# A change to a kernel

A Trainium2 kernel in Tile. Each change is traced through the code before it is run; then its result is given, and at the end why.

## The kernel

This version passes the check below. Parts that the changes do not touch are left out, as marked.

~~~python
from contextlib import ExitStack
import concourse.bass as bass
import concourse.tile as tile
from concourse import mybir
from concourse.bass import ds
from concourse._compat import with_exitstack
from concourse.masks import make_identity
F32 = mybir.dt.float32
I32 = mybir.dt.int32
AF = mybir.ActivationFunctionType
OP = mybir.AluOpType
AX = mybir.AxisListType
ENG = mybir.EngineType
P = 128
EPS = 1e-5
class _Kernel:
    def __init__(self, ctx, tc, a, out):
        self.ctx, self.tc, self.nc, self.a, self.out = ctx, tc, tc.nc, a, out
        self.N, self.D = a["x"].shape
        self.E = a["src"].shape[0]
        self.NT = -(-self.N // P)
        self.NP = self.NT * P
        self.EC = -(-self.E // P)
        self.NB = self.NT + 1
        self.GRP = 7
        et = (P * self.EC + self.NB * (P - 1)) // P
        self.ET = -(-et // self.GRP) * self.GRP
        self.main = ctx.enter_context(tc.tile_pool(name="main", bufs=1))
        self.work = ctx.enter_context(tc.tile_pool(name="work", bufs=2))
        self.psum = ctx.enter_context(
            tc.tile_pool(name="psum", bufs=1, space=bass.MemoryType.PSUM)
        )
        self.dram = ctx.enter_context(
            tc.tile_pool(name="dram", bufs=1, space=bass.MemoryType.DRAM)
        )
    def ps_a(self, name):
        return self.psum.tile([P, 1024], F32, tag="A", name=name, bufs=2)
    def ps_b(self, name):
        return self.psum.tile([P, 512], F32, tag="B", name=name, bufs=4)
    def row_bcast(self, dst, src, n, offset=0):
        ap = bass.AP(tensor=src.tensor, offset=src.offset + offset, ap=[[0, P], [1, n]])
        self.nc.sync.dma_start(dst, ap)
    def load_values(self, row, engine, most):
        loads, values = self.nc.values_load_multi_w_load_instructions(
            row, engines=[engine], min_val=0, max_val=most,
            skip_runtime_bounds_check_because="the row is clamped", bass_reorder=False,
        )
        for ins in loads:
            self.tc.keep_in_program_order(ins)
        return values
    def constants(self):
        nc, c = self.nc, self.main
        self.ident = c.tile([P, P], F32, name="ident")
        make_identity(nc, self.ident)
        self.ones = c.tile([P, P], F32, name="ones")
        nc.vector.memset(self.ones, 1.0)
        self.before = c.tile([P, P], F32, name="before")
# ... lines 58 to 61 left out
        self.eps = c.tile([P, 1], F32, name="eps")
        nc.vector.memset(self.eps, EPS)
        assert self.ET <= 512
        iota_i = self.work.tile([P, 512], I32, name="iota_i", bufs=1)
        nc.gpsimd.iota(iota_i, pattern=[[1, 512]], base=0, channel_multiplier=0)
        self.iota = c.tile([P, 512], F32, name="iota")
        nc.vector.tensor_copy(self.iota, iota_i)
        self.norow = c.tile([P, 1], F32, name="norow")
# ... lines 70 to 73 left out
    def load_x(self):
        nc, NT = self.nc, self.NT
        self.x = self.main.tile([P, NT, self.D], F32, name="x")
        full = self.N // P
        nc.gpsimd.memset(self.x[:, NT - 1, :], 0.0)
        xr = self.a["x"][0 : full * P, :].rearrange("(t p) d -> p t d", p=P)
        for t in range(0, full, 6):
            e = min(full, t + 6)
            nc.sync.dma_start(self.x[:, t:e, :], xr[:, t:e, :])
        if full < NT:
            nc.sync.dma_start(self.x[: self.N - full * P, NT - 1, :], self.a["x"][full * P :, :])
    def layer_norm(self, name):
        nc, NT = self.nc, self.NT
        mv = self.work.tile([P, NT, 2], F32, name="ln_mv", bufs=1)
        for t in range(NT):
            st = self.work.tile([P, 6], F32, name="ln_st", bufs=4)
            nc.vector.bn_stats(st, self.x[:, t, :])
            nc.vector.bn_aggr(mv[:, t, :], st)
        rs = self.work.tile([P, NT], F32, name="ln_rs", bufs=1)
        nc.scalar.activation(rs, mv[:, :, 1], AF.Sqrt, bias=self.eps)
        nc.vector.reciprocal(rs, rs)
        xn = self.main.tile([P, NT, self.D], F32, tag="xn", name=name)
# ... lines 96 to 101 left out
    def transposed(self, src, n, name, evac=None):
        nc, c = self.nc, n // P
        pt = self.ps_b(f"ps_{name}")
        for i in range(c):
            nc.tensor.transpose(pt[:, i * P : (i + 1) * P], src[:, i * P : (i + 1) * P], self.ident)
        dst = self.work.tile([P, c, P], F32, tag=f"T{c}", name=name, bufs=3)
        (evac or nc.scalar.copy)(dst.rearrange("p c q -> p (c q)"), pt[:, :n])
        return dst
    def ranked(self, pool, key, nb, cols, tiles, name):
        nc = self.nc
        cum = pool.tile([P, nb, cols], F32, name=f"{name}_cum")
        cnt = pool.tile([P, nb], F32, name=f"{name}_cnt")
        for b in range(nb):
            nc.vector.tensor_tensor_scan(
                cum[:, b, :], self.ones_row[:, :cols], key(b), 0.0, op0=OP.mult, op1=OP.add
            )
        nc.vector.tensor_copy(cnt, cum[:, :, cols - 1])
        ps = self.ps_b(f"{name}_ps")
        nc.tensor.matmul(ps[:, :nb], self.before, cnt, start=True, stop=True)
        ps2 = self.ps_b(f"{name}_ps2")
        nc.tensor.matmul(ps2[:, :nb], self.ones, cnt, start=True, stop=True)
        n_i = pool.tile([P, nb], I32, name=f"{name}_ni")
        nc.vector.tensor_scalar(n_i, ps2[:, :nb], float(P - 1), None, op0=OP.add)
        nc.vector.tensor_scalar(n_i, n_i, 7, None, op0=OP.logical_shift_right)
        n_f = pool.tile([P, nb], F32, name=f"{name}_nf")
        nc.vector.tensor_copy(n_f, n_i)
        end = pool.tile([P, nb], F32, name=f"{name}_end")
        nc.vector.tensor_tensor_scan(
            end, self.ones_row[:, :nb], n_f, 0.0, op0=OP.mult, op1=OP.add
        )
        base = pool.tile([P, nb], F32, name=f"{name}_base")
        nc.vector.tensor_sub(base, end, n_f)
        nc.vector.tensor_scalar(base, base, float(P), -1.0, op0=OP.mult, op1=OP.add)
        nc.vector.tensor_add(base, base, ps[:, :nb])
        for b in range(nb):
            nc.scalar.activation(
                cum[:, b, :], cum[:, b, :], AF.Identity, bias=base[:, b : b + 1]
            )
        bk = pool.tile([1, tiles], F32, name=f"{name}_bk")
        nc.vector.memset(bk, 0.0)
        for b in range(nb - 1):
            nc.vector.scalar_tensor_tensor(
                bk, self.iota[0:1, :tiles], end[0:1, b : b + 1], bk, op0=OP.is_ge, op1=OP.add
            )
        return cum, bk
    def split_position(self, pool, pos, cols, tiles, name):
        nc = self.nc
        pi = pool.tile([P, cols], I32, name=f"{name}_pi")
        nc.vector.tensor_copy(pi, pos)
        lo = pool.tile([P, cols], I32, name=f"{name}_lo")
        nc.vector.tensor_scalar(lo, pi, P - 1, None, op0=OP.bitwise_and)
        hi = pool.tile([P, cols], I32, name=f"{name}_hi")
        nc.vector.tensor_scalar(hi, pi, 7, None, op0=OP.logical_shift_right)
        return pi, lo, hi
    def load_edges(self, dst, src, pad):
        nc, EC = self.nc, self.EC
        rows, rest = divmod(self.E, EC)
        nc.gpsimd.memset(dst, pad)
        done = 0
        for n in (96, rows - 96):
            nc.sync.dma_start(
                dst[done : done + n, :],
                src[done * EC : (done + n) * EC].rearrange("(p t) -> p t", t=EC),
            )
            done += n
        if rest:
            nc.sync.dma_start(
                dst[rows : rows + 1, :rest], src[rows * EC : self.E].rearrange("(p t) -> p t", p=1)
            )
    def edge_table(self, name):
        nc, ET = self.nc, self.ET
        tab = self.dram.tile([P * ET, 3], F32, name=f"{name}_tab")
        with self.tc.tile_pool(name=f"{name}_init", bufs=1) as pool:
            z = pool.tile([P, ET, 3], F32, name=f"{name}_z")
            nc.gpsimd.memset(z, 0.0)
            nc.gpsimd.memset(z[:, :, 1], -1.0)
            nc.sync.dma_start(tab.rearrange("(p k) c -> p k c", p=P), z)
        return tab
    def sort_edges(self, name, seg, other, value, value_dtype, tab):
        nc, tc, EC, NB, ET = self.nc, self.tc, self.EC, self.NB, self.ET
        rec = self.main.tile([P, EC, 3], F32, tag="rec", name=f"{name}_rec")
        to = self.main.tile([P, EC], I32, tag="to", name=f"{name}_to")
        bucket = self.main.tile([1, ET // self.GRP, 8], I32, tag="bucket", name=f"{name}_bucket")
        with tc.tile_pool(name=f"{name}_sort", bufs=1) as pool:
            seg_i = pool.tile([P, EC], I32, name=f"{name}_seg")
            self.load_edges(seg_i, seg, self.NP)
            oth_i = pool.tile([P, EC], I32, name=f"{name}_oth")
            self.load_edges(oth_i, other, 0)
            val = pool.tile([P, EC], value_dtype, name=f"{name}_val")
            self.load_edges(val, value, 0)
            part = pool.tile([P, EC], I32, name=f"{name}_part")
            nc.vector.tensor_scalar(part, seg_i, P - 1, None, op0=OP.bitwise_and)
            nc.vector.tensor_copy(rec.bitcast(I32)[:, :, 0], oth_i)
            nc.vector.tensor_copy(rec[:, :, 1], part)
            nc.vector.tensor_copy(rec[:, :, 2], val)
            nc.vector.tensor_scalar(part, seg_i, 7, None, op0=OP.logical_shift_right)
            bf = pool.tile([P, EC], F32, name=f"{name}_bf")
            nc.vector.tensor_copy(bf, part)
            def key(b):
                oh = pool.tile([P, EC], F32, name=f"{name}_oh", bufs=2)
                nc.vector.tensor_scalar(oh, bf, float(b), None, op0=OP.is_equal)
                return oh
            cum, bk = self.ranked(pool, key, NB, EC, ET, name)
            pos = pool.tile([P, EC], F32, name=f"{name}_pos")
            nc.vector.memset(pos, 0.0)
            for b in range(NB):
                nc.vector.scalar_tensor_tensor(
                    cum[:, b, :], bf, float(b), cum[:, b, :], op0=OP.is_equal, op1=OP.mult
                )
                nc.vector.tensor_add(pos, pos, cum[:, b, :])
            _, lo, hi = self.split_position(pool, pos, EC, ET, name)
            nc.vector.scalar_tensor_tensor(to, lo, float(ET), hi, op0=OP.mult, op1=OP.add)
            nc.vector.memset(bucket, 0)
            nc.vector.tensor_copy(
                bucket[:, :, : self.GRP], bk.rearrange("o (g j) -> o g j", j=self.GRP)
            )
        sent = []
        def send(t):
            s = nc.gpsimd.indirect_dma_start(
                out=tab, out_offset=bass.IndirectOffsetOnAxis(ap=to[:, t : t + 1], axis=0),
                in_=rec[:, t, :], in_offset=None,
            )
            if sent:
                tc.declare_no_dep(s.ins, group=f"{name}_sent", reason="records of other edges")
            tc.add_to_no_dep_group(f"{name}_sent", s.ins)
            sent.append(s)
        def load():
            srt = self.main.tile([P, ET, 3], F32, tag="srt", name=f"{name}_srt")
            ld = nc.sync.dma_start(srt, tab.rearrange("(p k) c -> p k c", p=P))
            for s in sent:
                tc.add_manual_dep(
                    ld.ins, s.ins.name,
                    mybir.DependencyInfo(mybir.DependencyClass.Sync, mybir.DependencyReason.DATA),
                    reason="sorted records",
                )
            return srt
        return [lambda t=t: send(t) for t in range(EC)], load, bucket
    def edge_stages(self, pool, srt, bucket, table, width, near, messages, acc):
        nc, GRP = self.nc, self.GRP
        nv = near.shape[2]
        def gather(g):
            rows = pool.tile([P, GRP, width], F32, name="rows", bufs=3)
            for j in range(GRP):
                k = g * GRP + j
                nc.gpsimd.indirect_dma_start(
                    out=rows[:, j, :], out_offset=None, in_=table,
                    in_offset=bass.IndirectOffsetOnAxis(ap=srt.bitcast(I32)[:, k, 0:1], axis=0),
                )
            at = self.load_values(bucket[0:1, g, :GRP], ENG.DVE, self.NB - 1)
            oh = pool.tile([P, GRP, P], F32, name="oh", bufs=4)
            mine = pool.tile([P, GRP, nv], F32, name="mine", bufs=3)
            for j in range(GRP):
                k = g * GRP + j
                nc.vector.tensor_scalar(
                    oh[:, j, :], self.iota[:, :P], srt[:, k, 1:2], None, op0=OP.is_equal
                )
                nc.vector.tensor_copy(mine[:, j : j + 1, :], near[:, ds(at[j], 1), :])
            return rows, oh, at, mine
        def turn(g, rows, oh, at, mine):
            pt = self.ps_a("ps_oht")
            for j in range(GRP):
                nc.tensor.transpose(pt[:, j * P : (j + 1) * P], oh[:, j, :], self.ident)
            oht = pool.tile([P, GRP, P], F32, name="oht")
            nc.scalar.copy(oht.rearrange("p j q -> p (j q)"), pt[:, : GRP * P])
            return rows, oh, at, mine, oht
        def message(g, rows, oh, at, mine, oht):
            pe = self.ps_b("ps_near")
            for j in range(GRP):
                nc.tensor.matmul(
                    pe[:, j * nv : (j + 1) * nv], oht[:, j, :], mine[:, j, :], start=True, stop=True
                )
            own = pe[:, : GRP * nv].rearrange("p (j v) -> p j v", v=nv)
            return oh, at, messages(g, rows, own)
        def add(g, oh, at, msg):
            n = msg.shape[2]
            for j in range(GRP):
                pm = self.ps_b("ps_sum")
                nc.tensor.matmul(pm[:, :n], oh[:, j, :], msg[:, j, :], start=True, stop=True)
                nc.vector.tensor_tensor(
                    acc[:, ds(at[j], 1), :], acc[:, ds(at[j], 1), :], pm[:, None, :n], op=OP.add
                )
        return gather, turn, message, add
    def pipelined(self, *stages):
        groups, done = self.ET // self.GRP, {}
        for step in range(groups + len(stages) - 1):
            for i, stage in enumerate(stages):
                g = step - i
                if 0 <= g < groups:
                    done[g] = stage(g, *done.pop(g, ()))
    def heads_features(self):
        nc, a, NT, D = self.nc, self.a, self.NT, self.D
        H, _, O = a["L0_gnn_Ws"].shape
        self.H, self.O = H, O
        HO, C = H * O, D // P
        self.W0 = HO + H
        awl = 2 * O + 1
        small = self.main
        aw = small.tile([P, H, awl], F32, name="aw")
        self.row_bcast(aw.rearrange("p h o -> p (h o)"), a["L0_gnn_aw"], H * awl)
        self.aw = aw
        self.ab = small.tile([P, H], F32, name="ab")
        self.row_bcast(self.ab, a["L0_gnn_ab"], H)
        self.table0 = self.dram.tile([self.NP, self.W0], F32, name="table0")
        self.near0 = self.main.tile([P, self.NB, H], F32, name="near0")
        nc.vector.memset(self.near0, 0.0)
        with self.tc.tile_pool(name="feat", bufs=2) as pool:
            w = pool.tile([P, C, HO + 2 * H], F32, name="w_feat", bufs=1)
            bias = pool.tile([P, HO + 2 * H], F32, name="b_feat", bufs=1)
            self.row_bcast(bias[:, :HO], a["L0_gnn_bs"], HO)
            for c in range(C):
                nc.sync.dma_start(
                    w[:, c, :HO].rearrange("p (h o) -> p h o", h=H),
                    a["L0_gnn_Ws"][:, c * P : (c + 1) * P, :].rearrange("h p o -> p h o"),
                )
            tmp = pool.tile([P, H, O], F32, name="w_tmp")
            for dst in [w[:, c, :] for c in range(C)] + [bias]:
                for i, lo in enumerate((O, 0)):
                    nc.vector.tensor_mul(
                        tmp, dst[:, :HO].rearrange("p (h o) -> p h o", h=H), aw[:, :, lo : lo + O]
                    )
                    nc.vector.tensor_reduce(
                        dst[:, HO + i * H : HO + (i + 1) * H], tmp, AX.X, OP.add
                    )
            xn = self.layer_norm("xn0")
            t0v = self.table0.rearrange("(t p) c -> p t c", p=P)
            for t0 in range(0, NT, 5):
                f = pool.tile([P, 5, HO + 2 * H], F32, name="f0")
                n = min(5, NT - t0)
                for t in range(t0, t0 + n):
                    xt = self.transposed(xn[:, t, :], D, "x_t")
                    pf = self.ps_b("ps_f0")
                    for c in range(C):
                        nc.tensor.matmul(
                            pf[:, : HO + 2 * H], xt[:, c, :], w[:, c, :],
                            start=(c == 0), stop=(c == C - 1),
                        )
                    nc.vector.tensor_add(f[:, t - t0, :], pf[:, : HO + 2 * H], bias)
                nc.vector.tensor_copy(self.near0[:, t0 : t0 + n, :], f[:, :n, HO + H :])
                nc.sync.dma_start(t0v[:, t0 : t0 + n, :], f[:, :n, : self.W0])
    def heads_edges(self, srt, bucket):
        nc, NT, H, O, GRP, ET = self.nc, self.NT, self.H, self.O, self.GRP, self.ET
        HO, W = H * O, self.W0
        with self.tc.tile_pool(name="edge0", bufs=2) as pool:
            acc = pool.tile([P, self.NB, W], F32, name="acc0", bufs=1)
            nc.gpsimd.memset(acc, 0.0)
            own = pool.tile([P, ET, H], F32, name="own", bufs=1)
            for h in range(H):
                nc.vector.tensor_scalar(
                    own[:, :, h], srt[:, :, 2], self.aw[:, h, 2 * O : 2 * O + 1],
                    self.ab[:, h : h + 1], op0=OP.mult, op1=OP.add,
                )
            def messages(g, rows, near):
                s = pool.tile([P, GRP, H], F32, name="s0")
                nc.vector.tensor_add(s, near, rows[:, :, HO:])
                nc.vector.tensor_add(s, s, own[:, g * GRP : (g + 1) * GRP, :])
                nc.vector.tensor_scalar(s, s, -1.0 / 20.0, 0.0, op0=OP.mult, op1=OP.min)
                msg = pool.tile([P, GRP, W], F32, name="msg0")
                nc.scalar.activation(msg[:, :, HO:], s, AF.Exp)
                for h in range(H):
                    nc.vector.tensor_mul(
                        msg[:, :, h * O : (h + 1) * O], rows[:, :, h * O : (h + 1) * O],
                        msg[:, :, HO + h : HO + h + 1].to_broadcast([P, GRP, O]),
                    )
                return msg
            self.pipelined(*self.edge_stages(
                pool, srt, bucket, self.table0, W, self.near0, messages, acc
            ))
            r = pool.tile([P, NT, H], F32, name="r0", bufs=1)
            nc.vector.tensor_scalar(
                acc[:, NT - 1, HO:], acc[:, NT - 1, HO:], self.norow, None, op0=OP.add
            )
            nc.vector.reciprocal(r, acc[:, :NT, HO:])
            for h in range(H):
                v = acc[:, :NT, h * O : (h + 1) * O]
                nc.vector.tensor_mul(v, v, r[:, :, h : h + 1].to_broadcast([P, NT, O]))
            nc.vector.tensor_add(self.x, self.x, acc[:, :NT, :HO])
    def experts(self, fill):
        nc, tc, a, NT, D = self.nc, self.tc, self.a, self.NT, self.D
        NE, _, HID = a["L0_ffn_w1"].shape
        C, HC = D // P, HID // P
        RT = (2 * self.NP + NE * (P - 1)) // P
        with tc.tile_pool(name="moe", bufs=2) as pool:
            xtab = self.dram.tile([self.NP, D], F32, name="xtab")
            ytab = self.dram.tile([P * RT, D], F32, name="ytab")
            ttab = self.dram.tile([P * RT, 1], I32, name="ttab")
            gw = pool.tile([P, C, NE], F32, name="gw", bufs=1)
            nc.sync.dma_start(gw, a["L0_ffn_gate_w"].rearrange("(c p) e -> p c e", p=P))
            gb = pool.tile([P, NE], F32, name="gb", bufs=1)
            self.row_bcast(gb, a["L0_ffn_gate_b"], NE)
            zt = pool.tile([P, RT], I32, name="zt", bufs=1)
# ... lines 392 to 408 left out
            def big(name):
                return pool.tile(sh, F32, name=name, bufs=1)
            def col(name, dt=F32):
                return pool.tile([P, NT], dt, name=name, bufs=1)
            def wide(v):
                return v[:, :, None].to_broadcast(sh)
# ... lines 415 to 454 left out
            tok = pool.tile([P, NT], I32, name="tok", bufs=1)
# ... lines 456 to 474 left out
            who = pool.tile([P, RT], I32, name="who", bufs=1)
            ld = nc.sync.dma_start(who, ttab.rearrange("(p k) o -> p (k o)", p=P))
            for s in sent:
                tc.add_manual_dep(
# ... lines 479 to 482 left out
            expert = pool.tile([1, RT], I32, name="expert", bufs=1)
            nc.vector.tensor_copy(expert, bk)
            per = -(-len(fill) // RT)
            for k in range(RT):
                e = self.load_values(expert[0:1, k : k + 1], ENG.SP, NE - 1)[0]
                w12 = pool.tile([P, 2, C, HID], F32, name="w12", bufs=3)
# ... lines 489 to 493 left out
                w3 = pool.tile([P, HC, D], F32, name="w3", bufs=3)
# ... lines 495 to 497 left out
                xg = pool.tile([P, D], F32, name="xg", bufs=4)
# ... lines 499 to 510 left out
                hid = pool.tile([P, HID], F32, name="hid")
# ... lines 512 to 519 left out
                y = pool.tile([P, D], F32, name="y")
# ... lines 521 to 524 left out
            for t in range(NT):
                for i in range(2):
                    yg = pool.tile([P, D], F32, name="yg", bufs=6)
# ... lines 528 to 535 left out
    def relations_features(self):
        nc, a, NT, D = self.nc, self.a, self.NT, self.D
        C = D // P
        R = a["L1_gnn_rel_emb"].shape[0]
        self.R, self.W1 = R, D + 1
        W3 = a["L1_gnn_W3"].shape[0]
        self.table1 = self.dram.tile([self.NP, D + 1], F32, name="table1")
        self.near1 = self.main.tile([P, self.NB, 1], F32, name="near1")
        nc.vector.memset(self.near1, 0.0)
        self.rel_w = self.main.tile([P, -(-R // P), D], F32, name="rel_w")
        self.rel_s = self.main.tile([P, R], F32, name="rel_s")
        with self.tc.tile_pool(name="rel", bufs=2) as pool:
            w3 = pool.tile([P, W3 // P, W3], F32, name="w3a", bufs=1)
            nc.sync.dma_start(w3, a["L1_gnn_W3"].rearrange("(c p) j -> p c j", p=P))
            av = pool.tile([P, W3], F32, name="av", bufs=1)
            self.row_bcast(av, a["L1_gnn_a"], W3)
            wv = pool.tile([P, W3 // P], F32, name="wv", bufs=1)
# ... lines 553 to 557 left out
            wx = pool.tile([P, C, D + 2], F32, name="wx", bufs=1)
# ... lines 559 to 563 left out
            rt = pool.tile([P, C, R], F32, name="rt", bufs=1)
            for r0 in range(0, R, P):
                n = min(P, R - r0)
                re = pool.tile([P, D], F32, name="re")
# ... lines 568 to 592 left out
            for t0 in range(0, NT, 5):
                f = pool.tile([P, 5, D + 2], F32, name="f1")
# ... lines 595 to 606 left out
    def relations_edges(self, srt, bucket):
        nc, a, NT, D, R, GRP, ET = self.nc, self.a, self.NT, self.D, self.R, self.GRP, self.ET
        C = D // P
        W = D + R + 1
        with self.tc.tile_pool(name="edge1", bufs=2) as pool:
            acc = pool.tile([P, self.NB, W], F32, name="acc1", bufs=1)
            nc.gpsimd.memset(acc, 0.0)
            def messages(g, rows, near):
                msg = pool.tile([P, GRP, W], F32, name="msg1")
                sr = pool.tile([P, GRP], F32, name="sr")
# ... lines 617 to 622 left out
                s = pool.tile([P, GRP], F32, name="s1")
# ... lines 624 to 626 left out
                al = pool.tile([P, GRP], F32, name="al")
# ... lines 628 to 644 left out
            lw = pool.tile([P, C, 2, D], F32, name="lw", bufs=1)
            for i, w in enumerate(("L1_gnn_loop_weight", "L1_gnn_evolve_loop_weight")):
                nc.sync.dma_start(lw[:, :, i, :], a[w].rearrange("(c p) d -> p c d", p=P))
            for t in range(NT):
                pt = self.ps_b("ps_cnt")
                rc = [(r0, min(P, R - r0)) for r0 in range(0, R, P)]
                ct = pool.tile([P, len(rc), P], F32, name="ct")
# ... lines 652 to 670 left out
                v = pool.tile([P, D], F32, name="agg")
                nc.vector.tensor_add(v, acc[:, t, :D], pr[:, :D])
                nc.vector.scalar_tensor_tensor(xt, v, 0.0, xt, op0=OP.max, op1=OP.add)
                has = pool.tile([P, 2], F32, name="has")
# ... lines 675 to 682 left out
    def depths(self):
        nc, a, N, NT, D = self.nc, self.a, self.N, self.NT, self.D
        HID = a["L1_ffn_w1"].shape[1]
        C, HC = D // P, HID // P
        kk = max(1, int(0.5 * N))
        kk = kk - 1 if kk > 1 else 1
        with self.tc.tile_pool(name="ffn", bufs=2) as pool:
            w1 = pool.tile([P, C, HID], F32, name="w1", bufs=1)
            nc.sync.dma_start(w1, a["L1_ffn_w1"].rearrange("(c p) h -> p c h", p=P))
            w2 = pool.tile([P, HC, D], F32, name="w2", bufs=1)
            nc.sync.dma_start(w2, a["L1_ffn_w2"].rearrange("(c p) d -> p c d", p=P))
            b2 = pool.tile([P, D], F32, name="b2", bufs=1)
            self.row_bcast(b2, a["L1_ffn_b2"], D)
            wr = pool.tile([P, D], F32, name="wr", bufs=1)
            self.row_bcast(wr, a["L1_ffn_wr"], D)
            br = pool.tile([P, 1], F32, name="br", bufs=1)
            self.row_bcast(br, a["L1_ffn_br"], 1)
            b1r = pool.tile([HC, P], F32, name="b1r", bufs=1)
# ... lines 701 to 703 left out
            b1 = pool.tile([P, HC], F32, name="b1", bufs=1)
            nc.vector.tensor_copy(b1, pb[:, :HC])
            z = self.layer_norm("xn3")
            wc = pool.tile([P, NT], F32, name="wc", bufs=1)
            for t in range(NT):
                junk = pool.tile([P, D], F32, name="junk")
# ... lines 710 to 714 left out
            wrow = pool.tile([P, NT * P], F32, name="wrow", bufs=1)
# ... lines 716 to 724 left out
            after = pool.tile([P, P], F32, name="after", bufs=1)
# ... lines 726 to 729 left out
            rank = pool.tile([P, NT, 4], F32, name="rank", bufs=1)
            nc.vector.memset(rank, 0.0)
            for t in range(NT):
                w = wc[:, t : t + 1]
                lo, hi = t * P, min(N, (t + 1) * P)
                for i, (s, e, op) in enumerate(((0, lo, OP.is_ge), (lo, N, OP.is_gt))):
                    if e > s:
                        cmp = pool.tile([P, N], mybir.dt.bfloat16, name="cmp")
# ... lines 738 to 741 left out
                eq = pool.tile([P, P], F32, name="eq")
# ... lines 743 to 746 left out
            cf = pool.tile([P, NT], F32, name="cf", bufs=1)
            nc.vector.tensor_reduce(cf, rank, AX.X, OP.add)
            nc.vector.scalar_tensor_tensor(cf, cf, float(kk), wc, op0=OP.is_lt, op1=OP.mult)
            for t0 in range(0, NT, 4):
                nt = min(4, NT - t0)
                zt = pool.tile([P, C, 512], F32, name="zt4")
# ... lines 753 to 759 left out
                h = pool.tile([P, HC, 512], F32, name="h4")
# ... lines 761 to 770 left out
                for i in range(nt):
# ... lines 772 to 778 left out
                    o = pool.tile([P, D], F32, name="o", bufs=3)
# ... lines 780 to 783 left out
                    nc.vector.tensor_add(o, o, self.x[:, t, :])
                    n = min(P, N - t * P)
                    nc.sync.dma_start(self.out[t * P : t * P + n, :], o[:n, :])
    def run(self):
        a = self.a
        self.constants()
        nc = self.nc
        self.ones_row = self.main.tile([P, self.EC], F32, name="ones_row")
        nc.vector.memset(self.ones_row, 1.0)
        tab0, tab1 = self.edge_table("s0"), self.edge_table("s1")
        steps, load, bucket = self.sort_edges(
            "s0", a["src"], a["dst"], a["edge_weight"], F32, tab0
        )
        for step in steps:
            step()
        self.load_x()
        self.heads_features()
        self.heads_edges(load(), bucket)
        steps, load, bucket = self.sort_edges(
            "s1", a["dst"], a["src"], a["edge_type_200"], I32, tab1
        )
        self.experts(steps)
        self.relations_features()
        self.relations_edges(load(), bucket)
        self.depths()
@with_exitstack
def kernel_body(ctx: ExitStack, tc: tile.TileContext, a: dict, out: bass.AP):
    _Kernel(ctx, tc, a, out).run()
_INS = [
    "x", "src", "dst", "edge_type_200", "edge_weight",
    "L0_gnn_Ws", "L0_gnn_bs", "L0_gnn_aw", "L0_gnn_ab",
    "L0_ffn_gate_w", "L0_ffn_gate_b", "L0_ffn_w1", "L0_ffn_w2", "L0_ffn_w3",
# ... lines 816 to 819 left out
_OUTS = [((3125, 256), "float32")]
def kernel(**inputs):
# ... lines 822 to 828 left out
    for name in _INS:
        v = _np.ascontiguousarray(inputs[name])
        arrays[f"in_{name}_dram"] = v
        args[name] = nc.dram_tensor(
# ... lines 833 to 835 left out
    for i, (shape, dtype) in enumerate(_OUTS):
        dt = _mybir.dt.from_np(_np.dtype(dtype))
        outs.append(nc.dram_tensor(f"out_{i}_dram", shape, dt, kind="ExternalOutput").ap())
# ... lines 839 to 844 left out
~~~

## The check

Each version is built for the chip and then run in the instruction-level simulator with its race detector on. The run must end, and the outputs must be finite and agree with the reference within bounds. A version can fail by a data race, a semaphore race, a deadlock, NaN or inf, wrong values, a read of memory that it has not written, or a refusal by the build. The simulator fills memory that was never written with NaN and refuses most reads of bytes that still belong to an earlier tile. Tile gives a tile its slot at its first write; tiles of one tag take their slots in the order in which the code first writes them, while other ready work may be reordered; a deadlock over slots is found when the kernel is built.

## Change 1, to the kernel above

~~~diff
--- before.py
+++ after.py
@@ -6,6 +6,8 @@
 from concourse._compat import with_exitstack
 from concourse.masks import make_identity
 F32 = mybir.dt.float32
+BF16 = mybir.dt.bfloat16
+F16 = mybir.dt.float16
 I32 = mybir.dt.int32
 AF = mybir.ActivationFunctionType
 OP = mybir.AluOpType
@@ -23,7 +25,12 @@
         self.EC = -(-self.E // P)
         self.NB = self.NT + 1
         self.GRP = 7
-        et = (P * self.EC + self.NB * (P - 1)) // P
+        self.SC, self.SJ, self.CH = 32, 8, 8
+        self.NS = self.EC // self.SC
+        assert self.EC == self.NS * self.SC
+        most = self.SC * P + self.NT * (self.CH - 1)
+        self.NK = -(-most // (P * self.CH)) * self.CH
+        et = (self.E + self.NT * (self.NS * (self.CH - 1) + P - 1)) // P
         self.ET = -(-et // self.GRP) * self.GRP
         self.main = ctx.enter_context(tc.tile_pool(name="main", bufs=1))
         self.work = ctx.enter_context(tc.tile_pool(name="work", bufs=2))
@@ -168,74 +175,313 @@
             nc.sync.dma_start(
                 dst[rows : rows + 1, :rest], src[rows * EC : self.E].rearrange("(p t) -> p t", p=1)
             )
-    def edge_table(self, name):
-        nc, ET = self.nc, self.ET
-        tab = self.dram.tile([P * ET, 3], F32, name=f"{name}_tab")
+    def sort_constants(self, c):
+        nc, EC, NT = self.nc, self.EC, self.NT
+        NS, C, NK = self.NS, self.SC, self.NK
+        def row(name, pattern, n, dt, base=0, mult=0):
+            i = rows.tile([P, n], I32, tag="row_i", name=f"{name}_i", bufs=1)
+            nc.gpsimd.iota(i, pattern=pattern, base=base, channel_multiplier=mult)
+            t = c.tile([P, n], dt, name=name)
+            nc.vector.tensor_copy(t, i)
+            return t
+        J, KC = self.SJ, NK // self.CH
+        with self.tc.tile_pool(name="rows", bufs=1) as rows:
+            num_p = row("num_p", [[1, P], [0, J]], P * J, F16)
+            num_k = row("num_k", [[1, NK], [0, J]], NK * J, F16)
+            self.chunk_no = row("chunk_no", [[0, NS], [P, KC], [1, 1]], NS * KC, F32, mult=1)
+            self.tile_no = row("tile_no", [[P, 4], [1, 1]], 4, F32, mult=1)
+        self.num_p = num_p.rearrange("p (r j) -> p r j", j=J)
+        self.num_k = num_k.rearrange("p (r j) -> p r j", j=J)
+        def starts(name, n, step):
+            t = c.tile([P, n], F32, name=name)
+            nc.gpsimd.memset(t, 1.0)
+            nc.gpsimd.memset(t.rearrange("p (a b) -> p a b", b=step)[:, :, 0:1], 0.0)
+            return t
+        self.at_block = starts("at_block", EC, C)
+        self.at_bs = starts("at_bs", NT * NS, NS)
+        self.at_sb = starts("at_sb", NT * NS, NT)
+        self.before_h = c.tile([P, P], BF16, name="before_h")
+        nc.vector.tensor_copy(self.before_h, self.before)
+        self.ones_h = c.tile([P, P], BF16, name="ones_h")
+        nc.vector.memset(self.ones_h, 1.0)
+        self.ident_h = self.main.tile([P, P], F16, name="ident_h")
+        nc.vector.tensor_copy(self.ident_h, self.ident)
+    def edge_table(self, name, V):
+        nc, ET, CH = self.nc, self.ET, self.CH
+        trash = self.NS * P * (self.NK // CH)
+        tab = self.dram.tile([ET * P // CH + trash, CH * V], F16, name=f"{name}_tab")
         with self.tc.tile_pool(name=f"{name}_init", bufs=1) as pool:
-            z = pool.tile([P, ET, 3], F32, name=f"{name}_z")
+            z = pool.tile([P, P * V], F16, name=f"{name}_z")
             nc.gpsimd.memset(z, 0.0)
-            nc.gpsimd.memset(z[:, :, 1], -1.0)
-            nc.sync.dma_start(tab.rearrange("(p k) c -> p k c", p=P), z)
+            rows = tab[: ET * P // CH, :].rearrange("(k a) c -> k (a c)", a=P // CH)
+            for k in range(0, ET, P):
+                n = min(P, ET - k)
+                nc.sync.dma_start(rows[k : k + n, :], z[:n, :])
         return tab
-    def sort_edges(self, name, seg, other, value, value_dtype, tab):
-        nc, tc, EC, NB, ET = self.nc, self.tc, self.EC, self.NB, self.ET
-        rec = self.main.tile([P, EC, 3], F32, tag="rec", name=f"{name}_rec")
-        to = self.main.tile([P, EC], I32, tag="to", name=f"{name}_to")
-        bucket = self.main.tile([1, ET // self.GRP, 8], I32, tag="bucket", name=f"{name}_bucket")
-        with tc.tile_pool(name=f"{name}_sort", bufs=1) as pool:
-            seg_i = pool.tile([P, EC], I32, name=f"{name}_seg")
+    def sort_edges(self, pool, rp, name, seg, other, value, bits, tab):
+        nc, tc, EC, NT, ET = self.nc, self.tc, self.EC, self.NT, self.ET
+        NS, C, NK, CH, J = self.NS, self.SC, self.NK, self.CH, self.SJ
+        KC, PT = NK // CH, P // CH
+        assert CH == 8 and PT == 16
+        V = tab.shape[1] // CH
+        st = {}
+        def tl(shape, dt, nm, at=rp, **kw):
+            return at.tile(shape, dt, name=f"{name}_{nm}", **kw)
+        def tmp(dt):
+            return rp.tile([P, EC], dt, tag="tmp", name=f"{name}_tmp", bufs=4)
+        def load_in():
+            seg_i = tl([P, EC], I32, "seg")
             self.load_edges(seg_i, seg, self.NP)
-            oth_i = pool.tile([P, EC], I32, name=f"{name}_oth")
+            oth_i = tl([P, EC], I32, "oth")
             self.load_edges(oth_i, other, 0)
-            val = pool.tile([P, EC], value_dtype, name=f"{name}_val")
+            val = tl([P, EC], F32 if bits else I32, "val")
             self.load_edges(val, value, 0)
-            part = pool.tile([P, EC], I32, name=f"{name}_part")
+            vi = val.bitcast(I32) if bits else val
+            bi = tmp(I32)
+            nc.vector.tensor_scalar(bi, seg_i, 7, None, op0=OP.logical_shift_right)
+            bf = tl([P, EC], F32, "bf")
+            nc.vector.tensor_copy(bf, bi)
+            hot = tl([P, NT, EC], BF16, "hot")
+            for b in range(NT):
+                eng = nc.vector if b % 3 == 0 else nc.gpsimd
+                eng.tensor_scalar(hot[:, b, :], bf, float(b), None, op0=OP.is_equal)
+            dig = tl([P, V, EC], F16, "dig", pool)
+            part = tmp(I32)
             nc.vector.tensor_scalar(part, seg_i, P - 1, None, op0=OP.bitwise_and)
-            nc.vector.tensor_copy(rec.bitcast(I32)[:, :, 0], oth_i)
-            nc.vector.tensor_copy(rec[:, :, 1], part)
-            nc.vector.tensor_copy(rec[:, :, 2], val)
-            nc.vector.tensor_scalar(part, seg_i, 7, None, op0=OP.logical_shift_right)
-            bf = pool.tile([P, EC], F32, name=f"{name}_bf")
-            nc.vector.tensor_copy(bf, part)
-            def key(b):
-                oh = pool.tile([P, EC], F32, name=f"{name}_oh", bufs=2)
-                nc.vector.tensor_scalar(oh, bf, float(b), None, op0=OP.is_equal)
-                return oh
-            cum, bk = self.ranked(pool, key, NB, EC, ET, name)
-            pos = pool.tile([P, EC], F32, name=f"{name}_pos")
-            nc.vector.memset(pos, 0.0)
-            for b in range(NB):
+            a = tmp(I32)
+            nc.vector.tensor_scalar(a, oth_i, 1023, None, op0=OP.bitwise_and)
+            nc.scalar.copy(dig[:, 0, :], a)
+            h = tmp(I32)
+            nc.vector.tensor_scalar(
+                h, oth_i, 2, 0x300, op0=OP.logical_shift_right, op1=OP.bitwise_and
+            )
+            nc.vector.scalar_tensor_tensor(dig[:, 1, :], part, 1.0, h, op0=OP.add, op1=OP.add)
+            if bits:
+                for i, (sh, m) in enumerate(((0, 2047), (11, 2047), (22, 1023))):
+                    v = tmp(I32)
+                    nc.vector.tensor_scalar(
+                        v, vi, sh, m, op0=OP.logical_shift_right, op1=OP.bitwise_and
+                    )
+                    nc.scalar.copy(dig[:, 2 + i, :], v)
+            else:
+                nc.scalar.copy(dig[:, 2, :], vi)
+            st.update(bf=bf, hot=hot, dig=dig)
+        def places():
+            bf, hot = st["bf"], st["hot"]
+            n = NT * NS
+            hv = hot.rearrange("p b (s t) -> p b s t", t=C)
+            pre, tot = self.ps_b(f"{name}_pre"), self.ps_b(f"{name}_tot")
+            for w, ps in ((self.ones_h, tot), (self.before_h, pre)):
+                for t in range(C):
+                    nc.tensor.matmul(
+                        ps[:, :n].rearrange("p (b s) -> p b s", s=NS), w, hv[:, :, :, t],
+                        start=(t == 0), stop=(t == C - 1),
+                    )
+            def small(nm, k=n, dt=F32):
+                return tl([P, k], dt, nm)
+            def bs(t):
+                return t.rearrange("p (b s) -> p b s", s=NS)
+            def sb(t):
+                return t.rearrange("p (s b) -> p s b", b=NT)
+            ni = small("ni", dt=I32)
+            nc.vector.tensor_scalar(ni, tot[:, :n], float(CH - 1), None, op0=OP.add)
+            nc.vector.tensor_scalar(ni, ni, 3, None, op0=OP.logical_shift_right)
+            nf, nf2 = small("nf"), small("nf2")
+            nc.vector.tensor_copy(nf, ni)
+            nc.vector.tensor_copy(sb(nf2), bs(nf).rearrange("p b s -> p s b"))
+            gend, lend = small("gend"), small("lend")
+            nc.vector.tensor_tensor_scan(gend, self.at_bs, nf, 0.0, op0=OP.mult, op1=OP.add)
+            nc.vector.tensor_tensor_scan(lend, self.at_sb, nf2, 0.0, op0=OP.mult, op1=OP.add)
+            ti = small("ti", NT, I32)
+            nc.vector.tensor_scalar(ti, bs(gend)[:, :, NS - 1], float(PT - 1), None, op0=OP.add)
+            nc.vector.tensor_scalar(ti, ti, 4, None, op0=OP.logical_shift_right)
+            tf, tend = small("tf", NT), small("tend", NT)
+            nc.vector.tensor_copy(tf, ti)
+            nc.vector.tensor_tensor_scan(
+                tend, self.ones_row[:, :NT], tf, 0.0, op0=OP.mult, op1=OP.add
+            )
+            lst, dst = small("lst"), small("dst")
+            nc.vector.tensor_sub(lst, lend, nf2)
+            base = small("base")
+            nc.vector.scalar_tensor_tensor(
+                bs(base), sb(lst).rearrange("p s b -> p b s"), float(CH), bs(pre[:, :n]),
+                op0=OP.mult, op1=OP.add,
+            )
+            nc.vector.tensor_scalar(base, base, -1.0, None, op0=OP.add)
+            pos = tl([P, EC], F32, "pos")
+            nc.vector.tensor_scalar(pos, bf, float(NT), 8191.0, op0=OP.is_ge, op1=OP.mult)
+            for b in range(NT):
+                x = tl([P, EC], F32, "x", bufs=2)
+                nc.vector.tensor_scalar(x, bf, float(b), None, op0=OP.is_equal)
+                xs = x.rearrange("p (s t) -> p s t", t=C)[:, :, 0]
+                nc.vector.tensor_add(xs, xs, bs(base)[:, b, :])
+                cum = tl([P, EC], F32, "cum", bufs=2)
+                nc.vector.tensor_tensor_scan(
+                    cum, self.at_block, x, 0.0, op0=OP.mult, op1=OP.add
+                )
+                own = tl([P, EC], F32, "own", bufs=3)
                 nc.vector.scalar_tensor_tensor(
-                    cum[:, b, :], bf, float(b), cum[:, b, :], op0=OP.is_equal, op1=OP.mult
-                )
-                nc.vector.tensor_add(pos, pos, cum[:, b, :])
-            _, lo, hi = self.split_position(pool, pos, EC, ET, name)
-            nc.vector.scalar_tensor_tensor(to, lo, float(ET), hi, op0=OP.mult, op1=OP.add)
-            nc.vector.memset(bucket, 0)
-            nc.vector.tensor_copy(
-                bucket[:, :, : self.GRP], bk.rearrange("o (g j) -> o g j", j=self.GRP)
-            )
+                    own, bf, float(b), cum, op0=OP.is_equal, op1=OP.mult
+                )
+                nc.gpsimd.tensor_tensor(pos, pos, own, op=OP.add)
+            nc.vector.tensor_sub(tf, tend, tf)
+            nc.vector.tensor_sub(gend, gend, nf)
+            nc.vector.scalar_tensor_tensor(
+                sb(dst), tf[:, None, :].to_broadcast([P, NS, NT]), float(PT),
+                bs(gend).rearrange("p b s -> p s b"), op0=OP.mult, op1=OP.add,
+            )
+            delta = tl([P, NS, NT + 1], F32, "delta")
+            nc.vector.tensor_sub(delta[:, :, :NT], sb(dst), sb(lst))
+            trash = ET * PT
+            nc.vector.tensor_scalar(
+                delta[:, :, NT], self.chunk_no.rearrange("p (s k) -> p s k", k=KC)[:, :, 0],
+                0.0, float(trash), op0=OP.mult, op1=OP.add,
+            )
+            for s in range(1, NS):
+                nc.vector.memset(delta[:, s, NT : NT + 1], float(trash + s * KC * P))
+            step = small("step")
+            nc.vector.tensor_sub(sb(step), delta[:, :, 1:], delta[:, :, :NT])
+            qv = self.chunk_no.rearrange("p (s k) -> p s k", k=KC)
+            at = tl([P, NS, KC], F32, "at")
+            for s in range(NS):
+                ge = tl([P, KC, NT], F32, "ge", bufs=2)
+                nc.vector.tensor_tensor(
+                    ge, qv[:, s, :, None].to_broadcast([P, KC, NT]),
+                    sb(lend)[:, s, None, :].to_broadcast([P, KC, NT]), op=OP.is_ge,
+                )
+                nc.vector.tensor_tensor(
+                    ge, ge, sb(step)[:, s, None, :].to_broadcast([P, KC, NT]), op=OP.mult
+                )
+                nc.vector.tensor_reduce(at[:, s, :], ge, AX.X, OP.add)
+            nc.vector.tensor_add(at, at, qv)
+            nc.vector.tensor_tensor(
+                at, at, delta[:, :, 0:1].to_broadcast([P, NS, KC]), op=OP.add
+            )
+            to = tl([P, NS * KC], I32, "to", pool)
+            nc.vector.tensor_copy(to, at.rearrange("p s k -> p (s k)"))
+            below = tl([P, 4, NT], F32, "below")
+            nc.vector.tensor_tensor(
+                below, self.tile_no[:, :, None].to_broadcast([P, 4, NT]),
+                tend[:, None, :].to_broadcast([P, 4, NT]), op=OP.is_ge,
+            )
+            bk = tl([P, 4], F32, "bk")
+            nc.vector.tensor_reduce(bk, below, AX.X, OP.add)
+            bki = tl([P, 4], I32, "bki")
+            nc.vector.tensor_copy(bki, bk)
+            rows = self.dram.tile([4 * P, 1], I32, name=f"{name}_bkd")
+            nc.sync.dma_start(rows.rearrange("(i p) o -> p (i o)", p=P), bki)
+            nc.sync.dma_start(
+                st["bucket"][:, :, : self.GRP],
+                rows[:ET, :].rearrange("(g j) o -> o g j", j=self.GRP),
+            )
+            li = tmp(I32)
+            nc.vector.tensor_copy(li, pos)
+            pi = tmp(I32)
+            nc.vector.tensor_scalar(
+                pi, li, 3, P - 1, op0=OP.logical_shift_right, op1=OP.bitwise_and
+            )
+            pp = tl([P, EC], F16, "pp", pool)
+            nc.scalar.copy(pp, pi)
+            kh = tmp(I32)
+            nc.vector.tensor_scalar(
+                kh, li, 10, 3, op0=OP.logical_shift_right, op1=OP.logical_shift_left
+            )
+            nc.vector.tensor_scalar(li, li, CH - 1, None, op0=OP.bitwise_and)
+            kp = tl([P, EC], F16, "kp", pool)
+            nc.vector.tensor_tensor(kp, kh, li, op=OP.add)
+            st.update(pp=pp, kp=kp, to=to)
         sent = []
-        def send(t):
-            s = nc.gpsimd.indirect_dma_start(
-                out=tab, out_offset=bass.IndirectOffsetOnAxis(ap=to[:, t : t + 1], axis=0),
-                in_=rec[:, t, :], in_offset=None,
-            )
-            if sent:
-                tc.declare_no_dep(s.ins, group=f"{name}_sent", reason="records of other edges")
-            tc.add_to_no_dep_group(f"{name}_sent", s.ins)
-            sent.append(s)
+        def move(s):
+            pp, kp, dig, to = st["pp"], st["kp"], st["dig"], st["to"]
+            ps = self.ps_b(f"{name}_mv")
+            for j0 in range(0, C, J):
+                t0 = s * C + j0
+                hp = tl([P, P, J], F16, "hp", pool, bufs=3)
+                nc.vector.tensor_tensor(
+                    hp, self.num_p, pp[:, None, t0 : t0 + J].to_broadcast([P, P, J]),
+                    op=OP.is_equal,
+                )
+                hk = tl([P, NK, J], F16, "hk", pool, bufs=2)
+                nc.vector.tensor_tensor(
+                    hk, self.num_k, kp[:, None, t0 : t0 + J].to_broadcast([P, NK, J]),
+                    op=OP.is_equal,
+                )
+                rec = tl([P, NK, V, J], F16, "hv", pool, bufs=3)
+                nc.vector.tensor_tensor(
+                    rec, hk[:, :, None, :].to_broadcast([P, NK, V, J]),
+                    dig[:, None, :, t0 : t0 + J].to_broadcast([P, NK, V, J]), op=OP.mult,
+                )
+                for j in range(J):
+                    nc.tensor.matmul(
+                        ps[:, : NK * V], hp[:, :, j],
+                        rec[:, :, :, j].rearrange("p k v -> p (k v)"),
+                        start=(j0 + j == 0), stop=(j0 + j == C - 1),
+                    )
+            out = tl([P, NK * V], F16, "rec", pool, bufs=3)
+            nc.scalar.copy(out, ps[:, : NK * V])
+            for k in range(KC):
+                i = s * KC + k
+                d = nc.gpsimd.indirect_dma_start(
+                    out=tab, out_offset=bass.IndirectOffsetOnAxis(ap=to[:, i : i + 1], axis=0),
+                    in_=out[:, k * CH * V : (k + 1) * CH * V], in_offset=None,
+                )
+                if sent:
+                    tc.declare_no_dep(d.ins, group=f"{name}_sent", reason="other chunks")
+                tc.add_to_no_dep_group(f"{name}_sent", d.ins)
+                sent.append(d)
         def load():
             srt = self.main.tile([P, ET, 3], F32, tag="srt", name=f"{name}_srt")
-            ld = nc.sync.dma_start(srt, tab.rearrange("(p k) c -> p k c", p=P))
-            for s in sent:
-                tc.add_manual_dep(
-                    ld.ins, s.ins.name,
-                    mybir.DependencyInfo(mybir.DependencyClass.Sync, mybir.DependencyReason.DATA),
-                    reason="sorted records",
-                )
+            si = srt.bitcast(I32)
+            with tc.tile_pool(name=f"{name}_back", bufs=1) as bp:
+                nb = -(-ET // P)
+                d = [bp.tile([P, ET], I32, name=f"{name}_d{v}") for v in range(V)]
+                rows = tab[: ET * PT, :].rearrange("(k a) c -> k (a c)", a=PT)
+                tk = bp.tile([P, nb, P * V], F16, name=f"{name}_tk")
+                for i in range(nb):
+                    m = min(P, ET - i * P)
+                    ld = nc.sync.dma_start(tk[:m, i, :], rows[i * P : i * P + m, :])
+                    for s in sent:
+                        tc.add_manual_dep(
+                            ld.ins, s.ins.name,
+                            mybir.DependencyInfo(
+                                mybir.DependencyClass.Sync, mybir.DependencyReason.DATA
+                            ),
+                            reason="sorted records",
+                        )
+                for v in range(V):
+                    pt = self.psum.tile([P, 1024], F16, tag="B", name=f"{name}_pt", bufs=4)
+                    for i in range(nb):
+                        m = min(P, ET - i * P)
+                        nc.tensor.transpose(
+                            pt[:, i * P : i * P + m],
+                            tk[:m, i, :].rearrange("k (p v) -> k p v", v=V)[:, :, v],
+                            self.ident_h[:m, :m],
+                        )
+                    nc.vector.tensor_copy(d[v], pt[:, :ET])
+                hi = bp.tile([P, ET], I32, name=f"{name}_hi")
+                nc.vector.tensor_scalar(
+                    hi, d[1], 0x300, 2, op0=OP.bitwise_and, op1=OP.logical_shift_left
+                )
+                nc.vector.tensor_tensor(si[:, :, 0], hi, d[0], op=OP.bitwise_or)
+                nc.vector.tensor_scalar(d[1], d[1], 0xFF, None, op0=OP.bitwise_and)
+                nc.vector.tensor_scalar(srt[:, :, 1], d[1], -1.0, None, op0=OP.add)
+                if bits:
+                    nc.vector.scalar_tensor_tensor(
+                        d[2], d[3], 11, d[2], op0=OP.logical_shift_left, op1=OP.bitwise_or
+                    )
+                    nc.vector.scalar_tensor_tensor(
+                        si[:, :, 2], d[4], 22, d[2],
+                        op0=OP.logical_shift_left, op1=OP.bitwise_or,
+                    )
+                else:
+                    nc.vector.tensor_copy(srt[:, :, 2], d[2])
             return srt
-        return [lambda t=t: send(t) for t in range(EC)], load, bucket
+        st["bucket"] = self.main.tile(
+            [1, ET // self.GRP, 8], I32, tag="bucket", name=f"{name}_bucket"
+        )
+        load_in()
+        places()
+        return [lambda s=s: move(s) for s in range(NS)], load, st["bucket"]
     def edge_stages(self, pool, srt, bucket, table, width, near, messages, acc):
         nc, GRP = self.nc, self.GRP
         nv = near.shape[2]
@@ -790,19 +1036,26 @@
         nc = self.nc
         self.ones_row = self.main.tile([P, self.EC], F32, name="ones_row")
         nc.vector.memset(self.ones_row, 1.0)
-        tab0, tab1 = self.edge_table("s0"), self.edge_table("s1")
-        steps, load, bucket = self.sort_edges(
-            "s0", a["src"], a["dst"], a["edge_weight"], F32, tab0
-        )
-        for step in steps:
-            step()
-        self.load_x()
-        self.heads_features()
-        self.heads_edges(load(), bucket)
-        steps, load, bucket = self.sort_edges(
-            "s1", a["dst"], a["src"], a["edge_type_200"], I32, tab1
-        )
-        self.experts(steps)
+        tab0, tab1 = self.edge_table("s0", 5), self.edge_table("s1", 3)
+        tc = self.tc
+        with tc.tile_pool(name="sort_c", bufs=1) as consts:
+            self.sort_constants(consts)
+            with tc.tile_pool(name="sort0", bufs=1) as pool:
+                with tc.tile_pool(name="rank0", bufs=1) as rank:
+                    steps, load, bucket = self.sort_edges(
+                        pool, rank, "s0", a["src"], a["dst"], a["edge_weight"], True, tab0
+                    )
+                for step in steps:
+                    step()
+                self.load_x()
+            self.heads_features()
+            self.heads_edges(load(), bucket)
+            with tc.tile_pool(name="sort1", bufs=1) as pool:
+                with tc.tile_pool(name="rank1", bufs=1) as rank:
+                    steps, load, bucket = self.sort_edges(
+                        pool, rank, "s1", a["dst"], a["src"], a["edge_type_200"], False, tab1
+                    )
+                self.experts(steps)
         self.relations_features()
         self.relations_edges(load(), bucket)
         self.depths()
~~~

### Trace

1. Hunks in diff order.
- Header: names `BF16`, `F16`.
- `__init__`: `SC=32, SJ=8, CH=8`, `NS`, `NK`, new `ET`, and an assert on `EC`.
- `sort_constants`: number rows, reset masks, `before_h`, `ones_h` and `ident_h`, from pools `sort_c` and `rows` and from `main`.
- `edge_table`: an F16 DRAM table of 8-record chunk rows plus a trash area; only the first part is zeroed.
- `sort_edges`: `load_in` makes digits, `places` makes ranks and chunk destinations, `move` does one-hot matmuls into a tag B bank and KC scatters, and `load` transposes back through tag B.
- `run`: pools `sort_c`, `sort0/1`, `rank0/1`, with 11-like step counts instead of EC.

2. Sizes. N = 3125 gives NT = 25, NB = 26. E is not printed. `assert self.EC == self.NS * self.SC` needs EC divisible by 32; E = 45000 gives EC = 352, NS = 11, which is used below as an example. The real value cannot be checked here, so some build risk remains.
`most` = 4096 + 175 = 4271, so NK = 5·8 = 40 and KC = 5. `ET` = (45000 + 25·(77+127))//128 = 391, rounded to 392. Each (bucket, section) rounds up by at most 7 records and each bucket by at most 127, so 391 tiles hold the worst case. 392 ≤ 512 satisfies the iota assert and the four columns of `tile_no`.

3. Constants. `num_p` counts r·1 with j repeated, so element (r,j) = r; `num_k` is alike, up to 39. Both are exact in F16. `chunk_no` is 128·k + p for each section. `tile_no` is 128·i + p. The `row_i` ring has one slot, sized to 4096 bytes, and each iota waits for the previous copy. `at_bs` resets every NS, `at_sb` every NT, `at_block` every 32. Each matches the layout that its scan uses.

4. Digits. Is any digit inexact in F16? `oth & 1023` ≤ 1023. `part+1+h` ≤ 128 + 768 = 896. Weight bits split into 11, 11 and 10, at most 2047. F16 holds integers to 2048 exactly. Edge types are small. DVE shifts are raw-bit operations, as the Trainium skill (DVE scalar operands page) states, so `vi` is not rounded. The digits hold.

5. Ring `tmp`, four slots. First writes: bi, part, a, h, v, v, v, then li, pi, kh. `part` and `h` are last read by `dig[:, 1, :]`, issued before the second `v` is first written. No slot is needed while its successor is needed too, so no cycle arises. `x`, `cum` and `own` rotate with immediate readers.

6. Counts. `hv[:, :, :, t]` is [P,25,11], 275 columns into one 512-column bank. `pre` and `tot` take separate B tiles, each with one `start` at t = 0 and `stop` at t = 31. That is one open group per bank, so the written-bits clearing that the Trainium skill's PSUM page describes does not bite. All columns read, `[:, :n]`, are written.

7. Local positions. `base = lst*8 + pre - 1`. Adding it at t = 0 of each block and scanning with `at_block` gives base plus an inclusive count at each edge. The first edge of bucket 0, section 0, partition 0 gets 0 + 0 - 1 + 1 = 0. A pad edge has bf = 25: it gets 8191, then kp = 56 + 7 = 63, outside 0..39, and no one-hot column matches. Real positions stay below 4271 < 5120.

8. Chunk destinations. `at` = q + delta[0] + Σ(q ≥ lend_b)·step_b telescopes to q + delta of the owning bucket, empty buckets included. Past the last bucket, delta[NT] = 6272 + s·640. Section 0, q = 0, first bucket nonempty: destination 0. Section 10, q = 639 gives 6272 + 6400 + 639 = 13311, the last row of 6272 + 7040 = 13312. In bounds, and no two chunks share a row, which also justifies `declare_no_dep`. Memsets for s = 1..10 follow the whole-column write on the same region and Tile keeps their order.

9. Operand forms. `rec` has free dims [40,V,8], three of them, with zero steps at NK or V. `rec[:, :, :, j]` merges k and v into one step of 8. `hp[:, :, j]` is a [128,128] stationary with step 8. Matmul width is 40·5 = 200 fp32, within one bank. F16 outputs go to SBUF only. GpSimd operands (`hot`, `pos`, `own`) are all SBUF.

10. `move`. Over j0 = 0, 8, 16, 24 there are 32 matmuls; the first has start, the last stop. Position l lands at partition (l>>3)&127, column (l>>10)·8 + (l&7): partition p, chunk k is q = 128k + p, agreeing with `chunk_no`. Scatter index i = s·5 + k reads the same section and k. Every PSUM column is written, with zeros where no edge is. `out` has three slots, read by scatters that Tile tracks.

11. Ordering through DRAM. Is `tab` read before scatters land? Each of the four `ld` DMAs receives a Sync dependency on every entry of `sent`. The DMA page says queue order is not completion order; these semaphore edges supply it. Init DMAs precede the scatters; only dependencies within the group are dropped. `rows` for the bucket is written over 512 entries, then read to `:ET`, as tracked tile accesses. Column 7 of `bucket` is unwritten, but `load_values` reads only `:GRP`.

12. `load`. The rest of `tab`, the trash, is never read. Transposes write F16 into an F16 bank at columns 0, 128, 256, 384 with counts 128, 128, 128, 8. The PSUM page warns about odd counts and stepped outputs; here all are even, unit step and aligned. `tk[:m]` limits the read to loaded rows. Columns 0..391 are all written before the copy. The [P,1024] F16 tile is 2048 bytes, the B slot size.

13. Decode. `hi | d[0]` restores the index. An empty slot gives index 0, part -1, value 0, so `oh` is zero there and the gather is in range. `d[2]|d[3]<<11|d[4]<<22` restores the weight. Does `scalar_tensor_tensor` carry integer 11 as raw bits? The skill says a raw-bit immediate is a 32-bit pattern; whether this builder encodes it so is not visible. It remains a small risk.

14. Tile buckets. `bk` counts tend ≤ tile number; unused tiles get 25 = NB - 1, within `max_val`, and near row 25 is zeroed.

15. Pools. `hot`, `bf` and `val` are used only inside `load_in` and `places`, before `rank` closes. `dig`, `pp`, `kp` and `to` live in `pool`, open through all moves, `experts(steps)` included. With 11 steps `per` is 1; the lines consuming `fill` are left out. `sort_c` outlives both sorts, and `ident_h` is in `main` for the late `load()`. Space: about 7 KiB of constants plus 22 KiB at V = 5, less the removed `rec` and `to`; the full sum cannot be formed.

16. Weighing. No fault was found. The riskiest new access is the chunk scatter read back by `load`, closed by `tc.add_manual_dep` over all of `sent` and by the disjoint `delta` ranges. Leftover doubts are the `EC` assert, the integer immediate in `scalar_tensor_tensor` and unseen space. The forecast is a pass.

Verdict before the run: it passes the check (chance of passing: 77 in 100).

### Result

The version passed the check. It also gave the right result on a Trainium2 chip.

## Why change 1 passed

A near version deadlocked:

~~~text
DeadlockException: Deadlock detected!
  line 1092, in kernel: with _tile.TileContext(nc) as tc:
~~~

From that version to this one:

~~~diff
--- before.py
+++ after.py
@@ -205,5 +205,5 @@
         self.ones_h = c.tile([P, P], BF16, name="ones_h")
         nc.vector.memset(self.ones_h, 1.0)
-        self.ident_h = c.tile([P, P], F16, name="ident_h")
+        self.ident_h = self.main.tile([P, P], F16, name="ident_h")
         nc.vector.tensor_copy(self.ident_h, self.ident)
     def edge_table(self, name, V):
~~~

The easiest place to break was the lifetime of `ident_h`. It is written in `sort_constants` and read by `nc.tensor.transpose(..., self.ident_h[:m, :m])` inside `load()`. For s0, `self.heads_edges(load(), bucket)` stands inside `with tc.tile_pool(name="sort_c", bufs=1) as consts:`. For s1, `self.relations_edges(load(), bucket)` comes after that block has closed, and after `self.relations_features()`. The line `self.ident_h = self.main.tile([P, P], F16, name="ident_h")` puts the matrix in `main`, which stays open to the end.

The near version had `c.tile(...)`, with `c` the `sort_c` pool, and the build stopped with `Deadlock detected!`. That line is the only difference. The message names no tile or pair. The likely cycle is this: a tile's release depends on all its accessors, so the space of `sort_c` waits for the s1 transposes. Later pools such as `rel` likely need that space, while the transposes come behind that work in the code. Which later tile closed the cycle is not shown.

The deciding rule, from Tile's slot handling and the code: a tile read after its pool closes holds back the release that later tiles may need. The message confirms only a deadlock. The passing version built, passed the simulator and gave the right result on the chip.

The trace in hindsight. Step 15 decided it: "`ident_h` is in `main` for the late `load()`". It names the line that matters, though without the cycle, and step 16 ranks the chunk scatter as riskiest instead. One statement is false: step 9, "F16 outputs go to SBUF only". In `load`, transposes write F16 into the PSUM tile `pt`, as step 12 itself says. The result settles the doubts on the `EC` assert, on space, and on the integer shift immediate in `scalar_tensor_tensor`, the last by the chip run too. Step 2 assumed E = 45000, which is not printed, and later counts (NS, ET, 13312) rest on it. Step 15's space sum was left unformed.

To carry over. When a change adds a scoped pool around helpers that return deferred closures, find where each closure is called, and check that every tile it reads lives in a pool still open there.
